# A change to a kernel

A Trainium2 kernel in raw Bass. Each change is traced through the code before it is run; then its result is given, and at the end why.

## The inputs

From the reference program:

~~~python
kernel_name = 'mk_dlrm_tower_d1_rec_r8_baf3f6'
~~~

The reference program's inputs, by name, type and shape:

~~~text
dense_ctx: float32 [512, 16]
ids: int32 [512, 39]
tbl_0: float32 [125000, 16]
tbl_1: float32 [1250, 16]
tbl_2: float32 [125000, 16]
tbl_3: float32 [125000, 16]
tbl_4: float32 [1000, 16]
tbl_5: float32 [1000, 16]
tbl_6: float32 [1000, 16]
tbl_7: float32 [12500, 16]
tbl_8: float32 [125000, 16]
tbl_9: float32 [125000, 16]
tbl_10: float32 [125000, 16]
tbl_11: float32 [1000, 16]
tbl_12: float32 [1250, 16]
tbl_13: float32 [12500, 16]
tbl_14: float32 [125000, 16]
tbl_15: float32 [125000, 16]
tbl_16: float32 [1000, 16]
tbl_17: float32 [1250, 16]
tbl_18: float32 [12500, 16]
tbl_19: float32 [1250, 16]
tbl_20: float32 [1250, 16]
tbl_21: float32 [1250, 16]
tbl_22: float32 [12500, 16]
tbl_23: float32 [125000, 16]
tbl_24: float32 [12500, 16]
tbl_25: float32 [12500, 16]
tbl_26: float32 [1000, 16]
tbl_27: float32 [1250, 16]
tbl_28: float32 [1000, 16]
tbl_29: float32 [12500, 16]
tbl_30: float32 [1000, 16]
tbl_31: float32 [1000, 16]
tbl_32: float32 [125000, 16]
tbl_33: float32 [125000, 16]
tbl_34: float32 [1000, 16]
tbl_35: float32 [1250, 16]
tbl_36: float32 [125000, 16]
tbl_37: float32 [12500, 16]
tbl_38: float32 [12500, 16]
W_top1: float32 [272, 512]
b_top1: float32 [512]
W_top2: float32 [512, 256]
b_top2: float32 [256]
W_top3: float32 [256, 1]
L0_rec_W0: float32 [128, 1521]
L0_rec_W1: float32 [128, 4992]
~~~

## The kernel

This version passes the check below.

~~~python
from contextlib import ExitStack
import numpy as np
import concourse.bass as bass
from concourse import mybir
F32 = mybir.dt.float32
F32R = mybir.dt.float32r
I32 = mybir.dt.int32
ALU = mybir.AluOpType
ACT = mybir.ActivationFunctionType
P = 128
B, F, D, H = 512, 39, 16, 128
M1, M2, DENSE = 512, 256, 16
TILES = B // P
CB = 512 // D
COLS = P // CB
NG, GB = 4, 8
GF = F + 1
CHUNKS = 6
LEFT = F * (F + 1) // 2 - CHUNKS * P
STEPS = 4
SLOTS = COLS * STEPS
SPLIT = 2 * F
PARTS = 3
PF = F // PARTS
LAST = STEPS - 1
LROWS = 96
def base_fields():
    extra = list(range(LEFT, LEFT + P - 3 * F))
    return [p % 32 for p in range(96)] + [32 + (p % 7) for p in range(21)] + extra
def pair_tables():
    base = base_fields()
    want = [CHUNKS * base.count(v) + (v < LEFT) for v in range(F)]
    out = [{v} | {(v + s) % F for s in range(1, F // 2 + 1)} for v in range(F)]
    while True:
        over = [v for v in range(F) if len(out[v]) > want[v]]
        if not over:
            break
        came, queue = {over[0]: None}, [over[0]]
        for v in queue:
            if len(out[v]) < want[v]:
                break
            for w in sorted(out[v]):
                if w not in came:
                    came[w] = v
                    queue.append(w)
        while came[v] is not None:
            out[came[v]].remove(v)
            out[v].add(came[v])
            v = came[v]
    left = {v: sorted(out[v] - {v})[0] for v in range(LEFT)}
    rest = {v: sorted(out[v] - ({left[v]} if v in left else set())) for v in range(F)}
    partner = [[rest[base[p]].pop(0) for p in range(P)] for _ in range(CHUNKS)]
    return partner, left
def t_uses(first):
    uses = [("base", 0)] + ([] if first else [("xT", -2)])
    for c in range(COLS):
        if c + 1 < COLS:
            uses.append(("base", c + 1))
        uses.append(("tr", c))
        if c + 1 < COLS and not (first and c == 0):
            uses.append(("xT", c - 1))
    return uses
T_FIRST, T_LATER, T_END = t_uses(True), t_uses(False), [("xT", -2), ("xT", -1)]
def count(tile, per_tile, k):
    return k if tile is None else tile * per_tile + (per_tile + k)
def t_count(tile, use):
    if tile is None:
        return T_FIRST.index(use) + 1
    uses = T_END if isinstance(tile, int) else T_LATER
    return tile * len(T_LATER) + (len(T_FIRST) + uses.index(use) + 1)
def build(nc, ids, dense_t, sel, ident, ones_col, w0a, w0b, w1, wt1, wt2, wt3, b1, b2, tables, out):
    ctx = ExitStack()
    with ctx:
        def sb(name, shape, dt=F32):
            return ctx.enter_context(nc.sbuf_tensor(name, shape, dt))
        def ps(name, shape):
            return ctx.enter_context(nc.psum_tensor(name, shape, F32))
        def sem(name):
            return ctx.enter_context(nc.semaphore(name))
        ids_sb = sb("ids_sb", [P, TILES * F], I32)
        idx = sb("idx", [P, F], I32)
        emb = sb("emb", [P, F * D])
        emb_split = sb("emb_split", [P, SPLIT, D])
        embT = sb("embT", [SPLIT, P, D], F32R)
        sel_r = sb("sel_r", [SPLIT, (CHUNKS + 2) * P], F32R)
        ident_sb = sb("ident_sb", [P, P])
        base_sb = sb("base_sb", [P, 2, 512])
        prod = sb("prod", [P, STEPS, 2, 512])
        prod_hi = sb("prod_hi", [P, STEPS, 2, 512], F32R)
        prod_lo = sb("prod_lo", [P, LAST, 2, 512], F32R)
        w0_hi = sb("w0_hi", [P, CHUNKS + 1, H], F32R)
        w0_lo = sb("w0_lo", [P, CHUNKS, H], F32R)
        w1_sb = sb("w1_sb", [P, F, H])
        x1_sb = sb("x1_sb", [P, 2, 512])
        x1T_hi = sb("x1T_hi", [P, NG, H], F32R)
        x1T_lo = sb("x1T_lo", [P, NG, H], F32R)
        e_rows = sb("e_rows", [P, NG, SPLIT])
        e_diag = [sb(f"e_diag{i}", [P, NG, 2, GB, GF], F32R) for i in range(2)]
        ones_sb = sb("ones_sb", [P, GB])
        gram_sb = sb("gram_sb", [P, GF, P])
        z1T = sb("z1T", [P, B])
        z2T = sb("z2T", [P, B])
        denseT = sb("denseT", [DENSE, B])
        wt1_sb = sb("wt1_sb", [P, 2, M1])
        wt1d_sb = sb("wt1d_sb", [DENSE, M1])
        wt2_sb = sb("wt2_sb", [P, M1 // P, M2])
        wt3_sb = sb("wt3_sb", [P, M2 // P])
        b1_sb = sb("b1_sb", [P, M1 // P])
        b2_sb = sb("b2_sb", [P, M2 // P])
        y_sb = sb("y_sb", [1, B])
        w0a_sb = prod[:, 0, :, :].rearrange("p a n -> p (a n)")[:, 0:(CHUNKS + 1) * H]
        w0b_sb = prod[:, 1, :, :].rearrange("p a n -> p (a n)")[:, 0:(CHUNKS + 1) * H]
        sel_sb = prod[0:SPLIT, 2, :, :].rearrange("p a n -> p (a n)")
        h1 = prod[:, 0:2, :, :].rearrange("p s a n -> p (s a) n")
        h2 = prod[:, 2, :, :]
        sel_ps = [ps(f"sel_ps{i}", [P, 2, 512]) for i in range(2)]
        x1_ps = ps("x1_ps", [P, 512])
        t_ps = ps("t_ps", [P, 512])
        gz_ps = [ps(f"gz_ps{i}", [P, 512]) for i in range(2)]
        z_ps = gz_ps[1]
        ids_in = sem("ids_in")
        consts_in = sem("consts_in")
        w1_in = sem("w1_in")
        tower_in = sem("tower_in")
        idx_ready = sem("idx_ready")
        look_up_begun = sem("look_up_begun")
        looked_up = [sem(f"looked_up{p}") for p in range(PARTS)]
        sel_ready = sem("sel_ready")
        w0_sum = sem("w0_sum")
        w0_hi_done = sem("w0_hi_done")
        w0_ready = sem("w0_ready")
        diag_zero = sem("diag_zero")
        diag_ready = sem("diag_ready")
        emb_hi_done = sem("emb_hi_done")
        emb_lo_done = sem("emb_lo_done")
        emb_turned = sem("emb_turned")
        embT_done = sem("embT_done")
        t_full = sem("t_full")
        xT_hi_done = sem("xT_hi_done")
        t_free = sem("t_free")
        sel_done = sem("sel_done")
        mult_done = sem("mult_done")
        hi_done = sem("hi_done")
        lo_done = sem("lo_done")
        main_done = sem("main_done")
        x1_taken = sem("x1_taken")
        diag_in = [sem(f"diag_in{i}") for i in range(2)]
        g_done = sem("g_done")
        g_taken = sem("g_taken")
        z_done = sem("z_done")
        z1_taken = sem("z1_taken")
        z2_taken = sem("z2_taken")
        h1_ps_done = sem("h1_ps_done")
        h1_done = sem("h1_done")
        h2_ps_done = sem("h2_ps_done")
        h2_done = sem("h2_done")
        y_ps_done = sem("y_ps_done")
        y_done = sem("y_done")
        y_out = sem("y_out")
        block = ctx.enter_context(nc.Block())
        @block.sync
        def _(sp):
            sp.dma_start(ids_sb[:, :].rearrange("p (t f) -> p t f", f=F),
                         ids.rearrange("(t p) f -> p t f", p=P)).then_inc(ids_in, 16)
            sp.dma_start(sel_sb, sel).then_inc(consts_in, 16)
            sp.dma_start(w0a_sb, w0a).then_inc(consts_in, 16)
            sp.dma_start(w0b_sb, w0b).then_inc(consts_in, 16)
            sp.dma_start(ident_sb[:, :], ident).then_inc(consts_in, 16)
            sp.dma_start(ones_sb[:, :], ones_col).then_inc(consts_in, 16)
            sp.dma_start(w1_sb[:, :, :], w1).then_inc(w1_in, 16)
            sp.dma_start(denseT[:, :], dense_t).then_inc(tower_in, 16)
            sp.dma_start(wt1_sb[:, :, :], wt1[0:2 * P, :].rearrange("(k p) n -> p k n", p=P)).then_inc(tower_in, 16)
            sp.dma_start(wt1d_sb[:, :], wt1[2 * P:2 * P + DENSE, :]).then_inc(tower_in, 16)
            sp.dma_start(wt2_sb[:, :, :], wt2.rearrange("(k p) n -> p k n", p=P)).then_inc(tower_in, 16)
            sp.dma_start(wt3_sb[:, :], wt3).then_inc(tower_in, 16)
            sp.dma_start(b1_sb[:, :], b1).then_inc(tower_in, 16)
            sp.dma_start(b2_sb[:, :], b2).then_inc(tower_in, 16)
            sp.wait_ge(diag_ready, 2)
            def diagonals(tile):
                for c in range(COLS):
                    sp.wait_ge(t_free, t_count(tile, ("tr", c)))
                    for g in range(GB):
                        rows = slice(g * D, (g + 1) * D)
                        sp.dma_start(e_diag[c % 2][rows, :, :, g, 0:F].bitcast(F32),
                                     e_rows[rows, :, :].rearrange("p n (s f) -> p n s f", s=2),
                                     ).then_inc(diag_in[c % 2], 16)
            diagonals(None)
            with sp.Fori(0, TILES - 1) as u:
                diagonals(u)
            sp.wait_ge(y_done, 1)
            sp.dma_start(out, y_sb[:, :]).then_inc(y_out, 16)
            sp.wait_ge(y_out, 16)
        @block.gpsimd
        def _(pool):
            pool.wait_ge(ids_in, 16)
            def look_up(tile):
                first = 0 if tile is None else (tile + 1) * F
                for p in range(PARTS):
                    if tile is not None:
                        pool.wait_ge(emb_lo_done, tile * PARTS + (p + 1))
                    nc.gpsimd.tensor_copy(idx[:, p * PF:(p + 1) * PF],
                                          ids_sb[:, bass.ds(first + p * PF, PF)]).then_inc(idx_ready, 1)
                    pool.wait_ge(idx_ready, count(tile, PARTS, p + 1))
                    pool.sem_inc(look_up_begun, 1)
                    for f in range(p * PF, (p + 1) * PF):
                        pool.indirect_dma_start(
                            emb[:, f * D:(f + 1) * D], None, tables[f],
                            bass.IndirectOffsetOnAxis(ap=idx[:, f:f + 1], axis=0),
                        ).then_inc(looked_up[p], 16)
            look_up(None)
            with pool.Fori(0, TILES - 1) as u:
                look_up(u)
        @block.tensor
        def _(pe):
            def selector(c):
                return sel_r[:, c * P:(c + 1) * P]
            def column(c):
                return embT[:, c * CB:(c + 1) * CB, :].rearrange("p b d -> p (b d)")
            def t_turn(tile, use):
                if tile is not None or use != T_FIRST[0]:
                    pe.wait_ge(t_free, t_count(tile, use) - 1)
            def transpose_emb(tile, q):
                if q == 0:
                    pe.wait_ge(emb_lo_done, count(tile, PARTS, PARTS))
                if tile is not None:
                    pe.wait_ge(mult_done, count(tile, SLOTS, q - 1))
                for k in range(8):
                    mm = nc.tensor.transpose(sel_ps[q][0:SPLIT, k // 4, (k % 4) * P:(k % 4 + 1) * P],
                                             emb_split[:, :, 8 * q + k], ident_sb[:, :])
                mm.then_inc(emb_turned, 1)
            def base_rows(tile, c):
                t_turn(tile, ("base", c))
                nc.tensor.matmul(t_ps[:, :], selector(0), column(c), start=True, stop=True).then_inc(t_full, 1)
            def emb_rows(tile, c):
                t_turn(tile, ("tr", c))
                for g in range(NG):
                    b0 = c * CB + g * GB
                    mm = nc.tensor.transpose(
                        t_ps[:, g * SPLIT:(g + 1) * SPLIT],
                        embT[:, b0:b0 + GB, :].rearrange("p b d -> p (b d)").bitcast(F32),
                        ident_sb[0:SPLIT, 0:SPLIT])
                mm.then_inc(t_full, 1)
            def transpose_x1(tile, c):
                t_turn(tile, ("xT", c))
                pe.wait_ge(x1_taken, count(tile, COLS, c + 1))
                for g in range(NG):
                    mm = nc.tensor.transpose(t_ps[:, g * P:(g + 1) * P], x1_sb[:, c % 2, g * P:(g + 1) * P],
                                             ident_sb[:, :])
                mm.then_inc(t_full, 1)
            def partners(tile, n):
                c, s = divmod(n, STEPS)
                if n >= 2:
                    pe.wait_ge(mult_done, count(tile, SLOTS, n - 1))
                if n == 0:
                    pe.wait_ge(embT_done, count(tile, 2, 2))
                    if tile is None:
                        pe.wait_ge(sel_ready, 1)
                if s < LAST:
                    for a in range(2):
                        mm = nc.tensor.matmul(sel_ps[s % 2][:, a, :], selector(1 + 2 * s + a), column(c),
                                              start=True, stop=True)
                else:
                    mm = nc.tensor.matmul(sel_ps[s % 2][0:LROWS, 0, :], selector(1 + CHUNKS)[:, 0:LROWS],
                                          column(c), start=True, stop=True)
                mm.then_inc(sel_done, 1)
            def main(tile, n):
                c, s = divmod(n, STEPS)
                if tile is None and n == 0:
                    pe.wait_ge(w0_ready, 1)
                if s == 0 and (tile is not None or c > 0):
                    pe.wait_ge(x1_taken, count(tile, COLS, c))
                pe.wait_ge(lo_done, count(tile, SLOTS, n + 1))
                if s < LAST:
                    for a in range(2):
                        k = 2 * s + a
                        hi, lo = prod_hi[:, s, a, :], prod_lo[:, s, a, :]
                        nc.tensor.matmul(x1_ps[:, :], w0_hi[:, k, :], hi, start=(k == 0), stop=False)
                        nc.tensor.matmul(x1_ps[:, :], w0_hi[:, k, :], lo, start=False, stop=False)
                        mm = nc.tensor.matmul(x1_ps[:, :], w0_lo[:, k, :], hi, start=False, stop=False)
                else:
                    mm = nc.tensor.matmul(x1_ps[:, :], w0_hi[0:LROWS, CHUNKS, :], prod_hi[0:LROWS, s, 0, :],
                                          start=False, stop=True)
                mm.then_inc(main_done, 1)
            def gram(tile, c, g):
                if g == 0:
                    pe.wait_ge(t_free, t_count(tile, ("xT", c)))
                    if c < 0:
                        pe.wait_ge(diag_in[c % 2], tile * (2 * 16 * GB) + 2 * 16 * GB)
                    else:
                        pe.wait_ge(diag_in[c % 2], count(tile, 2 * 16 * GB, 16 * GB * (c // 2 + 1)))
                if tile is not None or c > 0 or g > 1:
                    pe.wait_ge(g_taken, count(tile, SLOTS, NG * c + g - 1))
                if tile is not None and (c, g) == (0, 1):
                    pe.wait_ge(z2_taken, tile + 1)
                o = gz_ps[g % 2][:, 0:GB * GF]
                e_hi = e_diag[c % 2][:, g, 0, :, :].rearrange("p b f -> p (b f)")
                e_lo = e_diag[c % 2][:, g, 1, :, :].rearrange("p b f -> p (b f)")
                nc.tensor.matmul(o, x1T_hi[:, g, :], e_hi, start=True, stop=False)
                nc.tensor.matmul(o, x1T_hi[:, g, :], e_lo, start=False, stop=False)
                nc.tensor.matmul(o, x1T_lo[:, g, :], e_hi, start=False, stop=True).then_inc(g_done, 1)
            def layer2(tile, j0, j1):
                if j0 == 0:
                    pe.wait_ge(g_taken, count(tile, SLOTS, 0))
                for j in range(j0, j1):
                    mm = nc.tensor.matmul(z_ps[:, 0:P], w1_sb[:, j, :], gram_sb[:, j, :],
                                          start=(j == 0), stop=(j == F - 1))
                if j1 == F:
                    mm.then_inc(z_done, 1)
            def grams(tile, c, g):
                if tile is not None or c >= 0:
                    gram(tile, c, g)
                    gram(tile, c, g + 1)
            def do_tile(tile):
                later = tile is not None
                transpose_emb(tile, 0)
                if later:
                    main(tile, -2)
                transpose_emb(tile, 1)
                if later:
                    main(tile, -1)
                partners(tile, 0)
                base_rows(tile, 0)
                partners(tile, 1)
                if later:
                    transpose_x1(tile, -2)
                partners(tile, 2)
                for n in range(SLOTS - 2):
                    c, s = divmod(n, STEPS)
                    main(tile, n)
                    if n + 3 < SLOTS:
                        partners(tile, n + 3)
                    if s == 0:
                        if c + 1 < COLS:
                            base_rows(tile, c + 1)
                        grams(tile, *((c - 2, 0) if c != 1 else (-1, 2)))
                    if s == 1:
                        if c != 1:
                            grams(tile, c - 2, 2)
                        emb_rows(tile, c)
                    if s == 2 and (later or c > 0):
                        transpose_x1(tile, c - 1)
                    if n == 3:
                        grams(tile, -1, 0)
                    if later and n in (5, 6, 7):
                        layer2(tile, (n - 5) * F // 3, (n - 4) * F // 3)
            pe.wait_ge(consts_in, 80)
            do_tile(None)
            pe.wait_ge(w1_in, 16)
            with pe.Fori(0, TILES - 1) as u:
                do_tile(u)
            end = TILES - 1
            main(end, -2)
            transpose_x1(end, -2)
            main(end, -1)
            grams(end, -2, 0)
            grams(end, -2, 2)
            transpose_x1(end, -1)
            grams(end, -1, 0)
            grams(end, -1, 2)
            layer2(end, 0, F)
            pe.wait_ge(tower_in, 7 * 16)
            pe.wait_ge(z1_taken, TILES)
            pe.wait_ge(z2_taken, TILES)
            for m in range(M1 // P):
                o = sel_ps[m // 2][:, m % 2, :]
                cols = slice(m * P, (m + 1) * P)
                nc.tensor.matmul(o, wt1_sb[:, 0, cols], z1T[:, :], start=True, stop=False)
                nc.tensor.matmul(o, wt1_sb[:, 1, cols], z2T[:, :], start=False, stop=False)
                nc.tensor.matmul(o, wt1d_sb[:, cols], denseT[:, :], start=False, stop=True).then_inc(h1_ps_done, 1)
            for m in range(M2 // P):
                o = [x1_ps, gz_ps[0]][m]
                for k in range(M1 // P):
                    pe.wait_ge(h1_done, k + 1)
                    mm = nc.tensor.matmul(o[:, :], wt2_sb[:, k, m * P:(m + 1) * P], h1[:, k, :],
                                          start=(k == 0), stop=(k == M1 // P - 1))
                mm.then_inc(h2_ps_done, 1)
            for k in range(M2 // P):
                pe.wait_ge(h2_done, k + 1)
                mm = nc.tensor.matmul(t_ps[0:1, :], wt3_sb[:, k:k + 1], h2[:, k, :],
                                      start=(k == 0), stop=(k == M2 // P - 1))
            mm.then_inc(y_ps_done, 1)
        @block.scalar
        def _(act):
            def copy(o, i):
                return nc.scalar.activation(o, i, ACT.Copy)
            def split_emb(tile):
                for p in range(PARTS):
                    act.wait_ge(looked_up[p], count(tile, 16 * PF, 16 * PF))
                    fields = slice(p * PF, (p + 1) * PF)
                    copy(emb_split[:, fields, :].bitcast(F32R),
                         emb[:, p * PF * D:(p + 1) * PF * D].rearrange("p (f d) -> p f d", d=D),
                         ).then_inc(emb_hi_done, 1)
            def take_embT(tile, q):
                act.wait_ge(emb_turned, count(tile, 2, q + 1))
                copy(embT[:, :, 8 * q:8 * q + 8].rearrange("p b d -> p d b"),
                     sel_ps[q][0:SPLIT, :, :].rearrange("p a (d b) -> p (a d) b", d=4)).then_inc(embT_done, 1)
            def take_base(tile, c):
                act.wait_ge(t_full, t_count(tile, ("base", c)))
                if tile is not None or c >= 2:
                    act.wait_ge(mult_done, count(tile, SLOTS, STEPS * (c - 1)))
                copy(base_sb[:, c % 2, :], t_ps[:, :]).then_inc(t_free, 1)
            def take_emb_rows(tile, c):
                if c < 0:
                    act.wait_ge(t_full, t_count(tile, uses_of(tile)[0]) - 1)
                else:
                    act.wait_ge(t_full, t_count(tile, ("tr", c)))
                if tile is not None or c > 0:
                    if c == -1:
                        act.wait_ge(diag_in[0], tile * (2 * 16 * GB) + 2 * 16 * GB)
                    elif c % 2:
                        act.wait_ge(diag_in[0], count(tile, 2 * 16 * GB, 16 * GB * (c // 2 + 1)))
                    else:
                        act.wait_ge(diag_in[1], count(tile, 2 * 16 * GB, 16 * GB * (c // 2)))
                copy(e_rows[:, :, :].rearrange("p n f -> p (n f)"), t_ps[:, 0:NG * SPLIT]).then_inc(t_free, 1)
            def uses_of(tile):
                return T_END if isinstance(tile, int) else T_LATER
            def take_x1T(tile, c):
                act.wait_ge(t_full, t_count(tile, ("xT", c)))
                copy(x1T_hi[:, :, :].rearrange("p n h -> p (n h)"), t_ps[:, :]).then_inc(xT_hi_done, 1)
            def products_hi(tile, n):
                s = n % STEPS
                act.wait_ge(mult_done, count(tile, SLOTS, n + 1))
                if tile is not None or n >= STEPS:
                    act.wait_ge(main_done, count(tile, SLOTS, n - STEPS + 1))
                if s < LAST:
                    copy(prod_hi[:, s, :, :], prod[:, s, :, :]).then_inc(hi_done, 1)
                else:
                    copy(prod_hi[0:LROWS, s, 0, :], prod[0:LROWS, s, 0, :]).then_inc(hi_done, 1)
            def take_x1(tile, c):
                act.wait_ge(main_done, count(tile, SLOTS, STEPS * (c + 1)))
                copy(x1_sb[:, c % 2, :], x1_ps[:, :]).then_inc(x1_taken, 1)
            def take_gram(tile, c, g):
                act.wait_ge(g_done, count(tile, SLOTS, NG * c + g + 1))
                if tile is not None and c == 0 and g == 0:
                    act.wait_ge(z_done, tile + 1)
                    act.wait_ge(z1_taken, tile + 1)
                b0 = (c % COLS) * CB + g * GB
                copy(gram_sb[:, :, b0:b0 + GB].rearrange("p j b -> p b j"),
                     gz_ps[g % 2][:, 0:GB * GF].rearrange("p (b j) -> p b j", b=GB)).then_inc(g_taken, 1)
            def take_grams(tile, c, g):
                if tile is not None or c >= 0:
                    take_gram(tile, c, g)
                    take_gram(tile, c, g + 1)
            def do_tile(tile):
                later = tile is not None
                split_emb(tile)
                if later:
                    take_grams(tile, -3, 2)
                    take_emb_rows(tile, -1)
                    products_hi(tile, -1)
                take_embT(tile, 0)
                take_embT(tile, 1)
                if later:
                    take_x1(tile, -1)
                take_base(tile, 0)
                products_hi(tile, 0)
                if later:
                    take_x1T(tile, -2)
                for n in range(SLOTS - 2):
                    c, s = divmod(n, STEPS)
                    products_hi(tile, n + 1)
                    if n == 4:
                        take_grams(tile, -1, 0)
                    if s == 1:
                        if c + 1 < COLS:
                            take_base(tile, c + 1)
                        take_grams(tile, *((c - 2, 0) if c != 1 else (-1, 2)))
                    if s == 2:
                        if c != 1:
                            take_grams(tile, c - 2, 2)
                        take_emb_rows(tile, c)
                    if s == 3:
                        if later or c > 0:
                            take_x1T(tile, c - 1)
                        take_x1(tile, c)
            act.wait_ge(w0_sum, 1)
            copy(w0_hi[:, :, :].rearrange("p k h -> p (k h)"), w0a_sb).then_inc(w0_hi_done, 1)
            do_tile(None)
            with act.Fori(0, TILES - 1) as u:
                do_tile(u)
            end = TILES - 1
            take_grams(end, -3, 2)
            take_emb_rows(end, -1)
            products_hi(end, -1)
            take_x1T(end, -2)
            take_x1(end, -1)
            take_grams(end, -2, 0)
            take_grams(end, -2, 2)
            take_x1T(end, -1)
            take_grams(end, -1, 0)
            take_grams(end, -1, 2)
            act.wait_ge(tower_in, 7 * 16)
            for m in range(M1 // P):
                act.wait_ge(h1_ps_done, m + 1)
                nc.scalar.activation(h1[:, m, :], sel_ps[m // 2][:, m % 2, :], ACT.Relu,
                                     bias=b1_sb[:, m:m + 1]).then_inc(h1_done, 1)
            for m in range(M2 // P):
                act.wait_ge(h2_ps_done, m + 1)
                nc.scalar.activation(h2[:, m, :], [x1_ps, gz_ps[0]][m][:, :], ACT.Relu,
                                     bias=b2_sb[:, m:m + 1]).then_inc(h2_done, 1)
            act.wait_ge(y_ps_done, 1)
            copy(y_sb[:, :], t_ps[0:1, :]).then_inc(y_done, 1)
        @block.vector
        def _(dve):
            def subtract(o, whole, hi):
                return nc.vector.tensor_tensor(o, whole, hi, ALU.subtract)
            def split_emb(tile):
                for p in range(PARTS):
                    dve.wait_ge(emb_hi_done, count(tile, PARTS, p + 1))
                    subtract(emb_split[:, F + p * PF:F + (p + 1) * PF, :],
                             emb[:, p * PF * D:(p + 1) * PF * D].rearrange("p (f d) -> p f d", d=D),
                             emb_split[:, p * PF:(p + 1) * PF, :]).then_inc(emb_lo_done, 1)
            def multiply(tile, n):
                c, s = divmod(n, STEPS)
                dve.wait_ge(sel_done, count(tile, SLOTS, n + 1))
                if s == 0:
                    dve.wait_ge(t_free, t_count(tile, ("base", c)))
                if tile is not None or n >= STEPS:
                    dve.wait_ge(hi_done, count(tile, SLOTS, n - STEPS + 1))
                if s < LAST:
                    base = base_sb[:, c % 2, :].unsqueeze(1).to_broadcast([P, 2, 512])
                    nc.vector.tensor_tensor(prod[:, s, :, :], sel_ps[s % 2][:, :, :], base,
                                            ALU.mult).then_inc(mult_done, 1)
                else:
                    nc.vector.tensor_tensor(prod[0:LROWS, s, 0, :], sel_ps[s % 2][0:LROWS, 0, :],
                                            base_sb[0:LROWS, c % 2, :], ALU.mult).then_inc(mult_done, 1)
            def products_lo(tile, n):
                s = n % STEPS
                dve.wait_ge(hi_done, count(tile, SLOTS, n + 1))
                if tile is not None or n >= STEPS:
                    dve.wait_ge(main_done, count(tile, SLOTS, n - STEPS + 1))
                if s < LAST:
                    subtract(prod_lo[:, s, :, :], prod[:, s, :, :],
                             prod_hi[:, s, :, :].bitcast(F32)).then_inc(lo_done, 1)
                else:
                    subtract(prod_hi[32:64, s, 0, :], prod[32:64, s, 0, :],
                             prod_hi[32:64, s, 0, :].bitcast(F32)).then_inc(lo_done, 1)
            def take_x1T(tile, c):
                dve.wait_ge(xT_hi_done, count(tile, COLS, c + 1))
                subtract(x1T_lo[:, :, :].rearrange("p n h -> p (n h)"), t_ps[:, :],
                         x1T_hi[:, :, :].rearrange("p n h -> p (n h)").bitcast(F32)).then_inc(t_free, 1)
            def take_z(tile):
                dve.wait_ge(g_taken, count(tile, SLOTS, 0))
                nc.vector.tensor_copy(z1T[:, bass.ds(tile * P, P)], gram_sb[:, F, :]).then_inc(z1_taken, 1)
                dve.wait_ge(z_done, tile + 1)
                nc.vector.tensor_copy(z2T[:, bass.ds(tile * P, P)], z_ps[:, 0:P]).then_inc(z2_taken, 1)
            def do_tile(tile):
                later = tile is not None
                split_emb(tile)
                if later:
                    products_lo(tile, -1)
                multiply(tile, 0)
                multiply(tile, 1)
                products_lo(tile, 0)
                if later:
                    take_x1T(tile, -2)
                for n in range(SLOTS - 2):
                    c, s = divmod(n, STEPS)
                    multiply(tile, n + 2)
                    products_lo(tile, n + 1)
                    if s == 3 and (later or c > 0):
                        take_x1T(tile, c - 1)
                    if n == 7 and later:
                        take_z(tile)
            for i in range(2):
                nc.vector.memset(e_diag[i][:, :, :, :, :].bitcast(F32), 0.0).then_inc(diag_zero, 1)
            dve.wait_ge(consts_in, 80)
            nc.vector.tensor_copy(sel_r[:, :], sel_sb).then_inc(sel_ready, 1)
            nc.vector.tensor_tensor(w0a_sb, w0a_sb, w0b_sb, ALU.add).then_inc(w0_sum, 1)
            dve.wait_ge(diag_zero, 2)
            for i in range(2):
                for g in range(NG):
                    last = nc.vector.tensor_copy(e_diag[i][:, g, 0, :, F], ones_sb[:, :])
                last.then_inc(diag_ready, 1)
            dve.wait_ge(w0_hi_done, 1)
            n = CHUNKS * H
            subtract(w0_lo[:, :, :].rearrange("p k h -> p (k h)"), w0a_sb[:, 0:n],
                     w0_hi[:, 0:CHUNKS, :].rearrange("p k h -> p (k h)").bitcast(F32))
            subtract(w0_hi[64:96, CHUNKS, :], w0a_sb[64:96, n:n + H],
                     w0_hi[64:96, CHUNKS, :].bitcast(F32)).then_inc(w0_ready, 1)
            do_tile(None)
            with dve.Fori(0, TILES - 1) as u:
                do_tile(u)
            end = TILES - 1
            products_lo(end, -1)
            take_x1T(end, -2)
            take_x1T(end, -1)
            take_z(end)
def kernel(**inputs):
    import concourse.bacc as bacc
    from concourse.bass_utils import run_bass_kernel_spmd
    partner, left = pair_tables()
    base = base_fields()
    sel = np.zeros((SPLIT, CHUNKS + 2, P), np.float32)
    rows = np.arange(P)
    left_rows = [(r + v, v, w) for r in (0, 32, 64) for v, w in left.items()]
    for s in range(2):
        sel[s * F + np.array(base), 0, rows] = 1
        for c in range(CHUNKS):
            sel[s * F + np.array(partner[c]), 1 + c, rows] = 1
        for p, _, w in left_rows:
            sel[s * F + w, 1 + CHUNKS, p] = 1
    w0 = np.asarray(inputs["L0_rec_W0"])
    w0a = np.zeros((P, CHUNKS + 1, H), w0.dtype)
    w0b = np.zeros((P, CHUNKS + 1, H), w0.dtype)
    for p, c, i, j in ([(p, c, base[p], partner[c][p]) for c in range(CHUNKS) for p in range(P)]
                       + [(p, CHUNKS, i, j) for p, i, j in left_rows]):
        w0a[p, c] = w0[:, i * F + j]
        if i != j:
            w0b[p, c] = w0[:, j * F + i]
    w1 = np.asarray(inputs["L0_rec_W1"]).reshape(H, H, F).transpose(1, 2, 0)
    arrays = {
        "ids": np.asarray(inputs["ids"]),
        "dense_t": np.asarray(inputs["dense_ctx"]).T,
        "sel": sel.reshape(SPLIT, -1),
        "ident": np.eye(P, dtype=np.float32),
        "ones_col": (np.arange(P)[:, None] // D == np.arange(GB)[None, :]).astype(np.float32),
        "w0a": w0a.reshape(P, -1),
        "w0b": w0b.reshape(P, -1),
        "w1": w1,
        "wt1": np.asarray(inputs["W_top1"]),
        "wt2": np.asarray(inputs["W_top2"]),
        "wt3": np.asarray(inputs["W_top3"]).reshape(M2 // P, P).T,
        "b1": np.asarray(inputs["b_top1"]).reshape(M1 // P, P).T,
        "b2": np.asarray(inputs["b_top2"]).reshape(M2 // P, P).T,
    }
    for f in range(F):
        arrays[f"tbl_{f}"] = np.asarray(inputs[f"tbl_{f}"])
    arrays = {n: np.ascontiguousarray(a) for n, a in arrays.items()}
    nc = bacc.Bacc("TRN2", target_bir_lowering=False, num_devices=1)
    aps = {n: nc.dram_tensor(f"{n}_dram", a.shape, mybir.dt.from_np(a.dtype), kind="ExternalInput").ap()
           for n, a in arrays.items()}
    out = nc.dram_tensor("y_dram", (1, B), F32, kind="ExternalOutput").ap()
    tables = [aps.pop(f"tbl_{f}") for f in range(F)]
    build(nc, tables=tables, out=out, **aps)
    r = run_bass_kernel_spmd(nc, [{f"{n}_dram": a for n, a in arrays.items()}], core_ids=[0])
    return r.results[0]["y_dram"].reshape(B, 1)
~~~

## The check

Each version is built for the chip and then run in the instruction-level simulator with its race detector on. The run must end, and the outputs must be finite and agree with the reference within bounds. A version can fail by a data race, a semaphore race, a deadlock, NaN or inf, wrong values, a read of memory that it has not written, or a refusal by the build. The simulator fills memory that was never written with NaN and refuses most reads of bytes that still belong to an earlier tile.

## Change 1, to the kernel above

~~~diff
--- before.py
+++ after.py
@@ -52,15 +52,17 @@
     partner = [[rest[base[p]].pop(0) for p in range(P)] for _ in range(CHUNKS)]
     return partner, left
 def t_uses(first):
-    uses = [("base", 0)] + ([] if first else [("xT", -2)])
-    for c in range(COLS):
-        if c + 1 < COLS:
-            uses.append(("base", c + 1))
-        uses.append(("tr", c))
-        if c + 1 < COLS and not (first and c == 0):
+    uses = [("emb", 0), ("base", 0)] if first else [("xT", -3), ("tr", -1), ("emb", 0), ("base", 0), ("xT", -2)]
+    for c in range(COLS - 1):
+        uses += [("base", c + 1), ("tr", c)]
+        if c < COLS - 2 and not (first and c == 0):
             uses.append(("xT", c - 1))
     return uses
-T_FIRST, T_LATER, T_END = t_uses(True), t_uses(False), [("xT", -2), ("xT", -1)]
+T_FIRST, T_LATER = t_uses(True), t_uses(False)
+T_END = [("xT", -3), ("tr", -1), ("xT", -2), ("xT", -1)]
+BEGIN = -5
+def steps(tile):
+    return range(BEGIN if tile is not None else 0, 0 if isinstance(tile, int) else SLOTS + BEGIN)
 def count(tile, per_tile, k):
     return k if tile is None else tile * per_tile + (per_tile + k)
 def t_count(tile, use):
@@ -95,7 +97,7 @@
         x1T_hi = sb("x1T_hi", [P, NG, H], F32R)
         x1T_lo = sb("x1T_lo", [P, NG, H], F32R)
         e_rows = sb("e_rows", [P, NG, SPLIT])
-        e_diag = [sb(f"e_diag{i}", [P, NG, 2, GB, GF], F32R) for i in range(2)]
+        e_diag = [sb(f"e_diag{i}", [P, NG, 2, GB, GF], F32R) for i in range(COLS)]
         ones_sb = sb("ones_sb", [P, GB])
         gram_sb = sb("gram_sb", [P, GF, P])
         z1T = sb("z1T", [P, B])
@@ -118,6 +120,8 @@
         t_ps = ps("t_ps", [P, 512])
         gz_ps = [ps(f"gz_ps{i}", [P, 512]) for i in range(2)]
         z_ps = gz_ps[1]
+        def emb_ps(q):
+            return [gz_ps[0], gz_ps[1], t_ps, gz_ps[0]][q]
         ids_in = sem("ids_in")
         consts_in = sem("consts_in")
         w1_in = sem("w1_in")
@@ -144,7 +148,7 @@
         lo_done = sem("lo_done")
         main_done = sem("main_done")
         x1_taken = sem("x1_taken")
-        diag_in = [sem(f"diag_in{i}") for i in range(2)]
+        diag_in = [sem(f"diag_in{i}") for i in range(COLS)]
         g_done = sem("g_done")
         g_taken = sem("g_taken")
         z_done = sem("z_done")
@@ -175,18 +179,19 @@
             sp.dma_start(wt3_sb[:, :], wt3).then_inc(tower_in, 16)
             sp.dma_start(b1_sb[:, :], b1).then_inc(tower_in, 16)
             sp.dma_start(b2_sb[:, :], b2).then_inc(tower_in, 16)
-            sp.wait_ge(diag_ready, 2)
+            sp.wait_ge(diag_ready, COLS)
             def diagonals(tile):
-                for c in range(COLS):
+                for c in range(0 if tile is None else -1, 0 if isinstance(tile, int) else COLS - 1):
                     sp.wait_ge(t_free, t_count(tile, ("tr", c)))
                     for g in range(GB):
                         rows = slice(g * D, (g + 1) * D)
-                        sp.dma_start(e_diag[c % 2][rows, :, :, g, 0:F].bitcast(F32),
+                        sp.dma_start(e_diag[c % COLS][rows, :, :, g, 0:F].bitcast(F32),
                                      e_rows[rows, :, :].rearrange("p n (s f) -> p n s f", s=2),
-                                     ).then_inc(diag_in[c % 2], 16)
+                                     ).then_inc(diag_in[c % COLS], 16)
             diagonals(None)
             with sp.Fori(0, TILES - 1) as u:
                 diagonals(u)
+            diagonals(TILES - 1)
             sp.wait_ge(y_done, 1)
             sp.dma_start(out, y_sb[:, :]).then_inc(y_out, 16)
             sp.wait_ge(y_out, 16)
@@ -214,30 +219,38 @@
         def _(pe):
             def selector(c):
                 return sel_r[:, c * P:(c + 1) * P]
+            def samples(b0, n):
+                return embT[:, b0:b0 + n, :].rearrange("p b d -> p (b d)")
             def column(c):
-                return embT[:, c * CB:(c + 1) * CB, :].rearrange("p b d -> p (b d)")
+                return samples(c % COLS * CB, CB)
             def t_turn(tile, use):
                 if tile is not None or use != T_FIRST[0]:
                     pe.wait_ge(t_free, t_count(tile, use) - 1)
             def transpose_emb(tile, q):
                 if q == 0:
                     pe.wait_ge(emb_lo_done, count(tile, PARTS, PARTS))
-                if tile is not None:
-                    pe.wait_ge(mult_done, count(tile, SLOTS, q - 1))
-                for k in range(8):
-                    mm = nc.tensor.transpose(sel_ps[q][0:SPLIT, k // 4, (k % 4) * P:(k % 4 + 1) * P],
-                                             emb_split[:, :, 8 * q + k], ident_sb[:, :])
+                    if tile is not None:
+                        pe.wait_ge(g_taken, count(tile, SLOTS, -3 * NG))
+                if q == 2:
+                    t_turn(tile, ("emb", 0))
+                if q == 3:
+                    pe.wait_ge(embT_done, count(tile, 3, 1))
+                for k in range(4):
+                    mm = nc.tensor.transpose(emb_ps(q)[0:SPLIT, k * P:(k + 1) * P],
+                                             emb_split[:, :, 4 * q + k], ident_sb[:, :])
                 mm.then_inc(emb_turned, 1)
             def base_rows(tile, c):
                 t_turn(tile, ("base", c))
+                if tile is None and c == 0:
+                    pe.wait_ge(embT_done, 3)
                 nc.tensor.matmul(t_ps[:, :], selector(0), column(c), start=True, stop=True).then_inc(t_full, 1)
             def emb_rows(tile, c):
                 t_turn(tile, ("tr", c))
                 for g in range(NG):
-                    b0 = c * CB + g * GB
+                    b0 = (c % COLS) * CB + g * GB
                     mm = nc.tensor.transpose(
                         t_ps[:, g * SPLIT:(g + 1) * SPLIT],
-                        embT[:, b0:b0 + GB, :].rearrange("p b d -> p (b d)").bitcast(F32),
+                        samples(b0, GB).bitcast(F32),
                         ident_sb[0:SPLIT, 0:SPLIT])
                 mm.then_inc(t_full, 1)
             def transpose_x1(tile, c):
@@ -249,10 +262,11 @@
                 mm.then_inc(t_full, 1)
             def partners(tile, n):
                 c, s = divmod(n, STEPS)
-                if n >= 2:
+                if tile is not None or n >= 2:
                     pe.wait_ge(mult_done, count(tile, SLOTS, n - 1))
                 if n == 0:
-                    pe.wait_ge(embT_done, count(tile, 2, 2))
+                    pe.wait_ge(t_free, t_count(tile, ("emb", 0)))
+                    pe.wait_ge(embT_done, count(tile, 3, 3))
                     if tile is None:
                         pe.wait_ge(sel_ready, 1)
                 if s < LAST:
@@ -284,17 +298,14 @@
             def gram(tile, c, g):
                 if g == 0:
                     pe.wait_ge(t_free, t_count(tile, ("xT", c)))
-                    if c < 0:
-                        pe.wait_ge(diag_in[c % 2], tile * (2 * 16 * GB) + 2 * 16 * GB)
-                    else:
-                        pe.wait_ge(diag_in[c % 2], count(tile, 2 * 16 * GB, 16 * GB * (c // 2 + 1)))
+                    pe.wait_ge(diag_in[c % COLS], count(tile, 16 * GB, 0 if c < 0 else 16 * GB))
                 if tile is not None or c > 0 or g > 1:
                     pe.wait_ge(g_taken, count(tile, SLOTS, NG * c + g - 1))
                 if tile is not None and (c, g) == (0, 1):
                     pe.wait_ge(z2_taken, tile + 1)
                 o = gz_ps[g % 2][:, 0:GB * GF]
-                e_hi = e_diag[c % 2][:, g, 0, :, :].rearrange("p b f -> p (b f)")
-                e_lo = e_diag[c % 2][:, g, 1, :, :].rearrange("p b f -> p (b f)")
+                e_hi = e_diag[c % COLS][:, g, 0, :, :].rearrange("p b f -> p (b f)")
+                e_lo = e_diag[c % COLS][:, g, 1, :, :].rearrange("p b f -> p (b f)")
                 nc.tensor.matmul(o, x1T_hi[:, g, :], e_hi, start=True, stop=False)
                 nc.tensor.matmul(o, x1T_hi[:, g, :], e_lo, start=False, stop=False)
                 nc.tensor.matmul(o, x1T_lo[:, g, :], e_hi, start=False, stop=True).then_inc(g_done, 1)
@@ -311,47 +322,44 @@
                     gram(tile, c, g)
                     gram(tile, c, g + 1)
             def do_tile(tile):
-                later = tile is not None
-                transpose_emb(tile, 0)
-                if later:
-                    main(tile, -2)
-                transpose_emb(tile, 1)
-                if later:
-                    main(tile, -1)
-                partners(tile, 0)
-                base_rows(tile, 0)
-                partners(tile, 1)
-                if later:
-                    transpose_x1(tile, -2)
-                partners(tile, 2)
-                for n in range(SLOTS - 2):
+                first, last = tile is None, isinstance(tile, int)
+                if first:
+                    for q in range(4):
+                        transpose_emb(tile, q)
+                    base_rows(tile, 0)
+                    for n in range(3):
+                        partners(tile, n)
+                for n in steps(tile):
                     c, s = divmod(n, STEPS)
                     main(tile, n)
-                    if n + 3 < SLOTS:
+                    if n + 3 < 0 or not last:
                         partners(tile, n + 3)
-                    if s == 0:
-                        if c + 1 < COLS:
-                            base_rows(tile, c + 1)
-                        grams(tile, *((c - 2, 0) if c != 1 else (-1, 2)))
-                    if s == 1:
-                        if c != 1:
-                            grams(tile, c - 2, 2)
+                    if n == -4:
+                        emb_rows(tile, -1)
+                    if n == -4 and not last:
+                        for q in range(4):
+                            transpose_emb(tile, q)
+                    if s == 0 and c >= 0:
+                        base_rows(tile, c + 1)
+                    if n == -3 and not last:
+                        base_rows(tile, 0)
+                    if (s == 1 and c != 1) or n == 4:
+                        grams(tile, c - 2, 0)
+                    if (s == 2 and c != 1) or n == 5:
+                        grams(tile, c - 2, 2)
+                    if s == 2 and c >= 0:
                         emb_rows(tile, c)
-                    if s == 2 and (later or c > 0):
+                    if s == 3 and not (first and c == 0):
                         transpose_x1(tile, c - 1)
-                    if n == 3:
-                        grams(tile, -1, 0)
-                    if later and n in (5, 6, 7):
-                        layer2(tile, (n - 5) * F // 3, (n - 4) * F // 3)
+                    if n in (6, 7, 8) and not first:
+                        layer2(tile, (n - 6) * F // 3, (n - 5) * F // 3)
             pe.wait_ge(consts_in, 80)
             do_tile(None)
             pe.wait_ge(w1_in, 16)
             with pe.Fori(0, TILES - 1) as u:
                 do_tile(u)
             end = TILES - 1
-            main(end, -2)
-            transpose_x1(end, -2)
-            main(end, -1)
+            do_tile(end)
             grams(end, -2, 0)
             grams(end, -2, 2)
             transpose_x1(end, -1)
@@ -391,29 +399,20 @@
                          emb[:, p * PF * D:(p + 1) * PF * D].rearrange("p (f d) -> p f d", d=D),
                          ).then_inc(emb_hi_done, 1)
             def take_embT(tile, q):
-                act.wait_ge(emb_turned, count(tile, 2, q + 1))
-                copy(embT[:, :, 8 * q:8 * q + 8].rearrange("p b d -> p d b"),
-                     sel_ps[q][0:SPLIT, :, :].rearrange("p a (d b) -> p (a d) b", d=4)).then_inc(embT_done, 1)
+                act.wait_ge(emb_turned, count(tile, 4, q + 1))
+                done = copy(embT[:, :, 4 * q:4 * q + 4].rearrange("p b d -> p d b"),
+                            emb_ps(q)[0:SPLIT, :].rearrange("p (d b) -> p d b", d=4))
+                done.then_inc(t_free if q == 2 else embT_done, 1)
             def take_base(tile, c):
                 act.wait_ge(t_full, t_count(tile, ("base", c)))
                 if tile is not None or c >= 2:
                     act.wait_ge(mult_done, count(tile, SLOTS, STEPS * (c - 1)))
                 copy(base_sb[:, c % 2, :], t_ps[:, :]).then_inc(t_free, 1)
             def take_emb_rows(tile, c):
-                if c < 0:
-                    act.wait_ge(t_full, t_count(tile, uses_of(tile)[0]) - 1)
-                else:
-                    act.wait_ge(t_full, t_count(tile, ("tr", c)))
+                act.wait_ge(t_full, t_count(tile, ("tr", c)))
                 if tile is not None or c > 0:
-                    if c == -1:
-                        act.wait_ge(diag_in[0], tile * (2 * 16 * GB) + 2 * 16 * GB)
-                    elif c % 2:
-                        act.wait_ge(diag_in[0], count(tile, 2 * 16 * GB, 16 * GB * (c // 2 + 1)))
-                    else:
-                        act.wait_ge(diag_in[1], count(tile, 2 * 16 * GB, 16 * GB * (c // 2)))
+                    act.wait_ge(diag_in[(c - 1) % COLS], count(tile, 16 * GB, 0 if c <= 0 else 16 * GB))
                 copy(e_rows[:, :, :].rearrange("p n f -> p (n f)"), t_ps[:, 0:NG * SPLIT]).then_inc(t_free, 1)
-            def uses_of(tile):
-                return T_END if isinstance(tile, int) else T_LATER
             def take_x1T(tile, c):
                 act.wait_ge(t_full, t_count(tile, ("xT", c)))
                 copy(x1T_hi[:, :, :].rearrange("p n h -> p (n h)"), t_ps[:, :]).then_inc(xT_hi_done, 1)
@@ -442,48 +441,48 @@
                     take_gram(tile, c, g)
                     take_gram(tile, c, g + 1)
             def do_tile(tile):
-                later = tile is not None
-                split_emb(tile)
-                if later:
-                    take_grams(tile, -3, 2)
-                    take_emb_rows(tile, -1)
-                    products_hi(tile, -1)
-                take_embT(tile, 0)
-                take_embT(tile, 1)
-                if later:
-                    take_x1(tile, -1)
-                take_base(tile, 0)
-                products_hi(tile, 0)
-                if later:
-                    take_x1T(tile, -2)
-                for n in range(SLOTS - 2):
+                first, last = tile is None, isinstance(tile, int)
+                if first:
+                    split_emb(tile)
+                    for q in range(4):
+                        take_embT(tile, q)
+                    take_base(tile, 0)
+                    products_hi(tile, 0)
+                for n in steps(tile):
                     c, s = divmod(n, STEPS)
-                    products_hi(tile, n + 1)
-                    if n == 4:
-                        take_grams(tile, -1, 0)
-                    if s == 1:
-                        if c + 1 < COLS:
-                            take_base(tile, c + 1)
-                        take_grams(tile, *((c - 2, 0) if c != 1 else (-1, 2)))
-                    if s == 2:
+                    if n + 1 < 0 or not last:
+                        products_hi(tile, n + 1)
+                    if n == BEGIN and not last:
+                        split_emb(tile)
+                    if s == 0 and not (first and c <= 1):
+                        take_x1T(tile, c - 2)
+                    if n == -4:
+                        take_emb_rows(tile, -1)
+                    if n == -4 and not last:
+                        for q in range(4):
+                            take_embT(tile, q)
+                    if s == 1 and c >= 0:
+                        take_base(tile, c + 1)
+                    if n == -3 and not last:
+                        take_base(tile, 0)
+                    if (s == 2 and c != 1) or n == 5:
+                        take_grams(tile, c - 2, 0)
+                    if s == 3:
+                        if c >= 0:
+                            take_emb_rows(tile, c)
                         if c != 1:
                             take_grams(tile, c - 2, 2)
-                        take_emb_rows(tile, c)
-                    if s == 3:
-                        if later or c > 0:
-                            take_x1T(tile, c - 1)
                         take_x1(tile, c)
+                    if n == 6:
+                        take_grams(tile, c - 2, 2)
             act.wait_ge(w0_sum, 1)
             copy(w0_hi[:, :, :].rearrange("p k h -> p (k h)"), w0a_sb).then_inc(w0_hi_done, 1)
             do_tile(None)
             with act.Fori(0, TILES - 1) as u:
                 do_tile(u)
             end = TILES - 1
-            take_grams(end, -3, 2)
-            take_emb_rows(end, -1)
-            products_hi(end, -1)
+            do_tile(end)
             take_x1T(end, -2)
-            take_x1(end, -1)
             take_grams(end, -2, 0)
             take_grams(end, -2, 2)
             take_x1T(end, -1)
@@ -545,30 +544,31 @@
                 dve.wait_ge(z_done, tile + 1)
                 nc.vector.tensor_copy(z2T[:, bass.ds(tile * P, P)], z_ps[:, 0:P]).then_inc(z2_taken, 1)
             def do_tile(tile):
-                later = tile is not None
-                split_emb(tile)
-                if later:
-                    products_lo(tile, -1)
-                multiply(tile, 0)
-                multiply(tile, 1)
-                products_lo(tile, 0)
-                if later:
-                    take_x1T(tile, -2)
-                for n in range(SLOTS - 2):
+                first, last = tile is None, isinstance(tile, int)
+                if first:
+                    split_emb(tile)
+                    multiply(tile, 0)
+                    multiply(tile, 1)
+                    products_lo(tile, 0)
+                for n in steps(tile):
                     c, s = divmod(n, STEPS)
-                    multiply(tile, n + 2)
-                    products_lo(tile, n + 1)
-                    if s == 3 and (later or c > 0):
-                        take_x1T(tile, c - 1)
-                    if n == 7 and later:
+                    if n + 2 < 0 or not last:
+                        multiply(tile, n + 2)
+                    if n + 1 < 0 or not last:
+                        products_lo(tile, n + 1)
+                    if n == BEGIN and not last:
+                        split_emb(tile)
+                    if s == 0 and not (first and c <= 1):
+                        take_x1T(tile, c - 2)
+                    if n == 8 and not first:
                         take_z(tile)
-            for i in range(2):
+            for i in range(COLS):
                 nc.vector.memset(e_diag[i][:, :, :, :, :].bitcast(F32), 0.0).then_inc(diag_zero, 1)
             dve.wait_ge(consts_in, 80)
             nc.vector.tensor_copy(sel_r[:, :], sel_sb).then_inc(sel_ready, 1)
             nc.vector.tensor_tensor(w0a_sb, w0a_sb, w0b_sb, ALU.add).then_inc(w0_sum, 1)
-            dve.wait_ge(diag_zero, 2)
-            for i in range(2):
+            dve.wait_ge(diag_zero, COLS)
+            for i in range(COLS):
                 for g in range(NG):
                     last = nc.vector.tensor_copy(e_diag[i][:, g, 0, :, F], ones_sb[:, :])
                 last.then_inc(diag_ready, 1)
@@ -582,7 +582,7 @@
             with dve.Fori(0, TILES - 1) as u:
                 do_tile(u)
             end = TILES - 1
-            products_lo(end, -1)
+            do_tile(end)
             take_x1T(end, -2)
             take_x1T(end, -1)
             take_z(end)
~~~

### Trace

1. Hunks in order.
- `t_uses`, `T_FIRST`, `T_LATER`, `T_END`: new use order of `t_ps`, with a new use `("emb", 0)`. `BEGIN`, `steps` are new.
- `e_diag`, `diag_in`: two become COLS = 4.
- `emb_ps(q)`: banks gz_ps[0], gz_ps[1], t_ps, gz_ps[0].
- sync: `diag_ready` target 4, column range -1..2, plus a call for tile 3.
- PE: `samples`, `column`, `transpose_emb` in four parts, a wait in `base_rows`, waits in `partners`, `gram` waits, a new `do_tile`.
- ACT: `take_embT` in four parts, incrementing `t_free` or `embT_done`; `take_emb_rows` waits; a new `do_tile`.
- DVE: new `do_tile`, four memsets, `diag_zero` target 4.

2. Use lists by hand. CB = 32, COLS = 4, SLOTS = 16. T_FIRST = emb0, base0, base1, tr0, base2, tr1, xT0, base3, tr2, which is 9 uses. T_LATER = xT-3, tr-1, emb0, base0, xT-2, base1, tr0, xT-1, base2, tr1, xT0, base3, tr2, which is 13. T_END has 4.
`steps(None)` is 0..10, `steps(u)` is -5..10, `steps(3)` is -5..-1.

3. Does the PE issue `t_ps` uses in that order? First tile: transpose_emb part 2, base0, then n=0 base1, n=2 tr0, n=4 base2, n=6 tr1, n=7 xT0, n=8 base3, n=10 tr2. This equals T_FIRST.
Later tile: n=-5 has divmod (-2,3), so xT-3; n=-4 tr-1 then emb; n=-3 base0; n=-1 xT-2; n=0 base1; n=2 tr0; n=3 xT-1; n=4 base2; n=6 tr1; n=7 xT0; n=8 base3; n=10 tr2. It equals T_LATER. Tile 3 gives xT-3, tr-1, xT-2, and xT-1 from the tail, equal to T_END. The order is sound.

4. Space. The growth is two e_diag buffers of 4·2·8·40·4 = 10240 bytes each. The large buffers are gram_sb 20480, w1_sb 19968, prod 16384, prod_hi 16384, prod_lo 12288 and e_diag 40960; with all the rest the sum is about 186 KB (186,220 bytes). The Trainium skill's SBUF page gives about 208 KiB usable per partition, so this fits.

5. Parts of `transpose_emb` in the first tile. Part 0 waits `emb_lo_done >= 3`. Output [78, 512] fp32 is one bank. Part 2 does `t_turn(None, ("emb", 0))`, and that use is T_FIRST[0], so it has no wait. Part 3 reuses gz_ps[0] and waits `embT_done >= 1`. ACT takes part 0 first, and that copy raises `embT_done` to 1. The reuse is ordered.
`emb_turned` reaches 4, and `take_embT` waits 1, 2, 3, 4. Copies 0, 1, 3 increment `embT_done` to 3, and copy 2 increments `t_free` to 1. Shapes: `(d b)` with d=4 gives b=128, matching `embT[:, :, 4q:4q+4]` rearranged to p d b. These agree.

6. `base_rows(None, 0)` now precedes `partners(None, 0)`, which holds the `sel_ready` wait. Can `selector(0)` be read too early? The PE has already passed `emb_lo_done >= 3`. DVE issues the `sel_r` copy long before `split_emb`, and between them waits on `w0_hi_done`, which needs `w0_sum` from an instruction after the copy. The page on PSUM calls the VectorE queue strict FIFO, so the copy stands ahead of these increments. No fault is found that comes ahead of the rest here.

7. Which increments feed `t_full`? `t_count` serves two semaphores, `t_full` and `t_free`, and the list now holds `("emb", 0)`.
For `t_free`, emb is counted: `done.then_inc(t_free if q == 2 else embT_done, 1)`.
For `t_full`, the increments in the PE block are in `base_rows` (`.then_inc(t_full, 1)`), `emb_rows` (`mm.then_inc(t_full, 1)`) and `transpose_x1` (`mm.then_inc(t_full, 1)`). `transpose_emb` ends in `mm.then_inc(emb_turned, 1)` for all q, part 2 included. Is there another increment elsewhere? The ACT, DVE, sync and Pool blocks have none on `t_full`. So the emb use is in the count but never adds to `t_full`.

8. The consequence in the first tile. ACT `take_base(None, 0)` does `act.wait_ge(t_full, t_count(tile, ("base", c)))`. T_FIRST.index(("base", 0)) is 1, so the target is 2. PE `base_rows(None, 0)` waits `t_free >= 1` and `embT_done >= 3`, both met, and raises `t_full` to 1.
Can PE reach the next `t_full` increment? Its order is `partners` 0, 1, 2, then main(0), partners(3), base_rows(1).
- partners(0): `t_free >= 1`, `embT_done >= 3`, `sel_ready >= 1` are met, and `sel_done` is 1.
- partners(1): n=1 with tile None has no mult wait, and `sel_done` is 2.
- partners(2): `if tile is not None or n >= 2` makes it wait `mult_done >= 1`.

9. Who gives `mult_done` 1? DVE `multiply(None, 0)` waits `sel_done >= 1`, met, and `t_free >= t_count(None, ("base", 0))` = 2. `t_free` is 1 after part 2 of the embedding; the second comes from the copy in `take_base(None, 0)`, which waits for `t_full >= 2`. So ACT waits for PE's second `t_full`, PE waits for DVE's first `mult_done`, and DVE waits for ACT's second `t_free`. The cycle closes on every schedule. Sync and Pool do not touch these three semaphores except that sync waits on `t_free`.

10. The remaining places, briefly. `diag_in[c % 4]` receives 8·16 = 128 per tile for each column. A gram with c < 0 at tile u targets u·128+128, which is the earlier tile's total, and this agrees. `take_emb_rows(u, 0)` waits `diag_in[3]` at (u+1)·128, and column -1 of tile u supplies it. `partners(u, -2)` at the loop's start is slot 14 of the earlier tile; the first tile issues partners 0..13, so the numbering continues. `transpose_emb` for later tiles waits `g_taken` at count -12, i.e. all grams up to column 0, before using both gz banks, and grams of column -3 come after the emb parts, with per-gram g_taken waits. For part 3 the counts 3 and 1 hold. These were not needed for the outcome, because the run never passes partners(None, 2).

11. Does anything fail before the stall? The instructions ahead of it include the constant loads, memsets, w0 preparation, look-ups, `split_emb`, the four emb transposes and base_rows. Their PSUM operands each lie in one bank, and each reuse of a bank is closed by the waits in steps 5 and 8. The certain fault is the missing `t_full` increment, met in the first tile: ACT sits at `t_full >= 2` with the value 1. The forecast is a deadlock.

Verdict before the run: it deadlocks (chance of passing: 2 in 100).

### Result

The version deadlocked.

~~~text
DeadlockException: Deadlock detected!
simulate(): machine quiescent with 22 timeline(s) still parked — deadlock:
  core 0 I-1280: parked on SemWait { wait: SyncWait { sync_type: semaphore, id: 119, ant_name: Some("t_full"), wait_mode: sem_ge_imm, wait_value: Some(2), wait_reg: None }, receive_overhead_ns: 8 }
  core 0 I-1681: parked on SemWait { wait: SyncWait { sync_type: semaphore, id: 121, ant_name: Some("t_free"), wait_mode: sem_ge_imm, wait_value: Some(2), wait_reg: None }, receive_overhead_ns: 7 }
[cut]
~~~

## Trying a fix

Steps 7 to 9 found it: `take_base` is parked at `t_full` 2, `multiply` at `t_free` 2, since part 2 raises only `emb_turned`. It must raise `t_full`. Likewise `take_emb_rows` skips column 2: `steps` ends at 10, slot 11 returns as -5; n == 10 must take it.

~~~diff
--- before.py
+++ after.py
@@ -239,5 +239,5 @@
                     mm = nc.tensor.transpose(emb_ps(q)[0:SPLIT, k * P:(k + 1) * P],
                                              emb_split[:, :, 4 * q + k], ident_sb[:, :])
-                mm.then_inc(emb_turned, 1)
+                mm.then_inc(t_full if q == 2 else emb_turned, 1)
             def base_rows(tile, c):
                 t_turn(tile, ("base", c))
@@ -400,5 +400,8 @@
                          ).then_inc(emb_hi_done, 1)
             def take_embT(tile, q):
-                act.wait_ge(emb_turned, count(tile, 4, q + 1))
+                if q == 2:
+                    act.wait_ge(t_full, t_count(tile, ("emb", 0)))
+                else:
+                    act.wait_ge(emb_turned, count(tile, 3, min(q + 1, 3)))
                 done = copy(embT[:, :, 4 * q:4 * q + 4].rearrange("p b d -> p d b"),
                             emb_ps(q)[0:SPLIT, :].rearrange("p (d b) -> p d b", d=4))
@@ -474,4 +477,6 @@
                             take_grams(tile, c - 2, 2)
                         take_x1(tile, c)
+                    if n == 10:
+                        take_emb_rows(tile, c)
                     if n == 6:
                         take_grams(tile, c - 2, 2)
~~~

Every entry of the use lists now raises `t_full` once and `t_free` once, and `emb_turned` counts three per tile, matching its new targets. At n == 10 the scalar block has already taken grams (0, 0) and (0, 1), so the tensor block can reach `emb_rows(tile, 2)` and no new cycle closes. SBUF use is unchanged. The remaining risk is a race or wrong count in later tiles, which the first run never reached; the hand count finds none. Chance of passing: 88 in 100.

The patched version passed the check.

The run confirms all three hunks together, in the simulator; the patched version was not run on a chip. The patch cures the fault and keeps the whole change. No run tested the n == 10 hunk alone, so its need rests on the code. The scalar block now waits for `emb_rows(tile, 2)` and `diag_in[1]` before the next call's `products_hi(tile, -4)`. The code shows no other place to mend.

## Why change 1 failed

The code's own counting decides the case: `t_count` gives the target of both `t_full` and `t_free`, so each listed use of `t_ps` owes one increment to each. Before the change the embedding transposes used `sel_ps` and were in no use list, and every listed use raised both.

The second fault breaks the same rule on the side of `t_free`. The old scalar loop ran to n = 13 and took column 2 at n = 10. After the change nothing took `("tr", 2)`, so `t_free` would have stopped at 8, while `transpose_x1(tile, -3)` of the first loop pass needs 9. No run showed this stall, since the first fault hid it.

A chip would hang too, since the waits form a cycle whatever the timing.

The trace in hindsight. Steps 7 to 9 decided it, and they hold.

Step 10 left a gap. It checked the DMA counts of column -1 and the later tiles' waits, but never ran ACT's `if c >= 0:` over n = 0..10, so the uncopied `("tr", 2)` went unseen. Step 3 compared only PE's order with the use lists. The patched version takes column 2 at n == 10. Its passing run shows that the early `selector(0)` read of step 6 and the space sum of step 4 raise no fault in the check.

To carry over. When a use is added to a list whose index sets the target of both a full and a free semaphore, check that each use has exactly one increment on each. When a loop's range is shifted, list each engine's uses separately and compare them with that list, the last column included.
